# A change to a kernel

A Trainium2 kernel in raw Bass. Each change is traced through the code before it is run; then its result is given, and at the end why.

## The inputs

From the reference program:

~~~python
kernel_name = 'mk_macaron_d1_jaxref_r8_c119d0'
~~~

The reference program's inputs, by name, type and shape:

~~~text
L0_attn_hidden_states: float32 [4, 512, 256]
L0_attn_wq_a: float32 [256, 64]
L0_attn_q_a_norm_w: float32 [64]
L0_attn_wq_b: float32 [64, 2048]
L0_attn_wkv_a: float32 [256, 128]
L0_attn_kv_a_norm_w: float32 [64]
L0_attn_wkv_b: float32 [64, 2048]
L0_attn_wo: float32 [1024, 256]
L0_ffn_gate_kernel: float32 [256, 8]
L0_ffn_w0_kernel: float32 [8, 256, 512]
L0_ffn_w1_kernel: float32 [8, 256, 512]
L0_ffn_wo_kernel: float32 [8, 512, 256]
~~~

## The kernel

This version passes the check below. Parts that the changes do not touch are left out, as marked.

~~~python
import math
from contextlib import ExitStack, contextmanager
import numpy as np
import concourse.bass as bass
from concourse import mybir
F32 = mybir.dt.float32
F32R = mybir.dt.float32r
I32 = mybir.dt.int32
U32 = mybir.dt.uint32
ALU = mybir.AluOpType
ACT = mybir.ActivationFunctionType
AX = mybir.AxisListType
P = 128
B, S, D = 4, 512, 256
T = B * S
NT = T // P
GT = S // P
NG = NT // GT
KC = D // P
E, TOPK, MLP = 8, 2, 512
MC = MLP // P
REGION = T + P
TILES = (T * TOPK + E * (P - 1)) // P
SPARE = TILES - T * TOPK // P
ROW = D + 2
SKIP = 1 << 20
WEXP = 2 * KC * MLP + MC * D
WPIECE = WEXP // 3
NH, HD, ROPE = 16, 64, 64
HALF = ROPE // 2
PAIRS = NH // 2
SCALE = (HD + ROPE) ** -0.5
NPAIR = B * PAIRS
LN_EPS, RMS_EPS = 1e-5, 1e-6
# ... lines 35 to 41 left out
    low, high = max(math.floor(corr(fast)), 0), min(math.ceil(corr(slow)), ROPE - 1)
    if low == high:
        high = high + 0.001
# ... lines 45 to 49 left out
C_ID, C_UP, C_ONE = 0, P, 2 * P
C_IOTA = 3 * P
C_BASE = C_IOTA + E
C_J = C_BASE + E
C_STEP = C_J + TILES
C_HALF = C_STEP + NT
C_KCOS = C_HALF + NT
C_KSIN = C_KCOS + GT * HALF
C_COS = C_KSIN + GT * HALF
C_SIN = C_COS + S
C_ALL = C_SIN + S
def constants():
# ... lines 62 to 73 left out
    c[:, C_COS:C_SIN] = np.tile(cos.T, (4, 1))
    c[:, C_SIN:C_ALL] = np.tile(sin.T, (4, 1))
# ... lines 76 to 78 left out
    def __init__(self, eng, sem):
        self.eng, self.sem, self.done, self.it = eng, sem, 0, 0
        self.per = 0
    @contextmanager
    def loop(self, i, times, per):
        start = self.done
        self.it, self.per = i, per
        yield
        assert self.done - start == per, (self.done - start, per)
        self.it, self.per, self.done = 0, 0, start + times * per
    def step(self, ins):
        ins.then_inc(self.sem, 1)
        self.done += 1
    def settle(self):
        self.eng.wait_ge(self.sem, self.it * self.per + self.done)
def build(nc, x_in, wq_a, qn_w, wq_b, wkv_a, kvn_w, wkv_b, wo, gate, w0, w1, wout, const, ids_in, out):
    xs = nc.dram_tensor("rows_by_expert", [E * REGION + SPARE * P, ROW], F32, kind="Internal").ap()
    xd = nc.dram_tensor("x_after_moe", [T, D], F32, kind="Internal").ap()
    invd = nc.dram_tensor("inverse_sums", [NPAIR, 2 * S], F32, kind="Internal").ap()
    atd = nc.dram_tensor("attended_transposed", [B * PAIRS * P, S], F32, kind="Internal").ap()
    ctx = ExitStack()
    with ctx:
        def sb(name, shape, dt=F32):
            return ctx.enter_context(nc.sbuf_tensor(name, shape, dt))
        def sem(name):
            return ctx.enter_context(nc.semaphore(name))
        def sems(name, n):
            return [sem(f"{name}{k}") for k in range(n)]
        bank = [ctx.enter_context(nc.psum_tensor(f"bank{k}", [P, 512], F32)) for k in range(8)]
# ... lines 108 to 119 left out
        zrow = sb("empty_rows", [P, ROW])
# ... lines 121 to 134 left out
        def area(at, shape, parts=P):
            n = int(np.prod(shape))
            v = shared[0:parts, at:at + n]
            names = "abcd"[:len(shape)]
            return v.rearrange(f"p ({' '.join(names)}) -> p {' '.join(names)}", **dict(zip(names, shape)))
        def split_area(t, at, shape):
            n = int(np.prod(shape))
            names = "abcd"[:len(shape)]
            return t[:, at:at + n].rearrange(f"p ({' '.join(names)}) -> p {' '.join(names)}", **dict(zip(names, shape)))
# ... lines 144 to 222 left out
        raw, rawl, inv, att = ([area((5 + 2 * n + k) * S, [S]) for k in range(2)] for n in range(4))
        invT = area(13 * S, [P], 8)
        vcur = [split_area(split, par * 2 * GT * 3 * HD, [2, GT, 3 * HD]) for par in range(2)]
        o = 4 * GT * 3 * HD
        qh, ql = ([[split_area(split, o + (4 * k + 2 * par + hh) * S, [S]) for hh in range(2)] for par in range(2)]
                  for k in range(2))
# ... lines 229 to 237 left out
               area(o, [KC, S])]
        attl = [area(o + 1024 + k * PAIRS * S, [PAIRS, S]) for k in range(2)]
        const_in, x_in_sem = sem("const_in"), sems("x_group_in", NG)
        attw_in, xd_copied, spare_zeroed = sem("attw_in"), sem("xd_copied"), sem("spare_zeroed")
        zrow_ready = sem("zrow_ready")
        own_v, own_a, own_p = sem("own_v"), sem("own_a"), sem("own_p")
        veps_ready, rstd_ready = sems("veps_ready", 3), sems("rstd_ready", 3)
# ... lines 245 to 251 left out
        carry_ready, counts_psum, tables_ready, tails_zeroed = sems("carry_ready", 2), sems("counts_psum", 2), sems("tables_ready", 2), sems("tails_zeroed", 2)
# ... lines 253 to 268 left out
        wc_high, wc_low_due, wcur_ready = (sem(f"query_weights_{k}") for k in ("high", "low_due", "ready"))
        qa_psum, qb_psum, qz_psum = sem("qa_psum"), sem("qb_psum"), sem("qz_psum")
        ropeA_sb, ropeB_sb, rope_ready = sem("ropeA_sb"), sem("ropeB_sb"), sem("rope_ready")
        qz_high, qz_low, rope_high, rope_low = sem("qz_high"), sem("qz_low"), sem("rope_high"), sem("rope_low")
        v_filled, vcur_ready = sem("v_filled"), sem("values_ready")
        s_psum, max_ready, exp_ready = sem("s_psum"), sem("max_ready"), sem("exp_ready")
        pT_psum, pT_high, pT_low = sem("pT_psum"), sem("pT_high"), sem("pT_low")
        o_psum, raw_sb, raw_added = sem("o_psum"), sem("raw_sb"), sem("raw_added")
        pinv_ready, invT_psum, invT_sb, inv_stored = sem("pinv_ready"), sem("invT_psum"), sem("invT_sb"), sem("inv_stored")
        inv_in = sems("inv_in", 2)
        att_ready, att_stored = sem("att_ready"), sems("att_stored", 2)
        attl_in = sems("attl_in", 2)
        wo_psum, x2_ready, out_stored = sem("wo_psum"), sem("x2_ready"), sems("out_stored", 2)
        block = ctx.enter_context(nc.Block())
        def expert_steps(eng, step):
            step(0, 0)
            for k in (1, 2, 3):
                step(0, k)
            with eng.Fori(1, TILES // 3 - 1) as i:
                for k in (1, 2, 3):
                    step(i, k)
            for k in (1, 2):
                step(TILES // 3 - 1, k)
        def is_first(i, k):
            return isinstance(i, int) and (i, k) == (0, 0)
        def is_last(i, k):
            return isinstance(i, int) and 3 * i + k == TILES - 1
        @block.sync
        def _(sp):
# ... lines 298 to 300 left out
            for g in range(NG):
                sp.dma_start(xall[:, g * GT:(g + 1) * GT, :],
                             x_in[g].rearrange("(t p) d -> p t d", p=P)).then_inc(x_in_sem[g], 16)
            sp.dma_start(wproj[:, :, 0:2 * HD], wkv_a.rearrange("(c p) n -> p c n", p=P)).then_inc(attw_in, 16)
            sp.dma_start(wproj[:, :, 2 * HD:3 * HD], wq_a.rearrange("(c p) n -> p c n", p=P)).then_inc(attw_in, 16)
            sp.dma_start(norm_w[0:HD, 1:2], kvn_w.rearrange("(p a) -> p a", a=1)).then_inc(attw_in, 16)
# ... lines 307 to 309 left out
            sp.dma_start(stage_kv, wkv_b).then_inc(attw_in, 16)
            sp.dma_start(stage_o, wo.rearrange("(h v) n -> v h n", v=HD)).then_inc(attw_in, 16)
            def load_expert(f, e):
                to = wraw[:, bass.ds(e % 2, 1), :].rearrange("p a n -> p (a n)")
                for at, w, chunks, n in ((0, w0, KC, MLP), (KC * MLP, w1, KC, MLP), (2 * KC * MLP, wout, MC, D)):
                    sp.dma_start(to[:, at:at + chunks * n].rearrange("p (c n) -> p c n", c=chunks),
                                 w[bass.ds(e, 1)].rearrange("a (c p) n -> p (a c) n", p=P)).then_inc(w_in[f], 16)
            load_expert(0, 0)
            load_expert(0, 1)
            sp.dma_start(xd, x_in.rearrange("b s d -> (b s) d")).then_inc(xd_copied, 16)
            sp.wait_ge(zrow_ready, 2)
            for k in range(SPARE):
                at = E * REGION + k * P
                sp.dma_start(xs[at:at + P, :], zrow[:, :]).then_inc(spare_zeroed, 16)
            def moe(f):
                sp.wait_ge(tables_ready[f], 1)
                for e in range(E):
                    n = sp.value_load(cnt_i[0:1, e:e + 1], min_val=0, max_val=T)
                    sp.dma_start(xs[bass.ds(n + e * REGION, P), :], zrow[:, :]).then_inc(tails_zeroed[f], 16)
                if f == 0:
                    sp.wait_ge(spare_zeroed, 16 * SPARE)
                sp.wait_ge(tails_zeroed[f], 16 * E)
                for u in range(2):
                    sp.wait_ge(scattered[f][u], 16 * GT * TOPK * NG // 2)
                sp.wait_ge(wlo_ready[f], 3)
                sp.wait_ge(w_in[f], 2 * 48)
                load_expert(f, 2)
                def load_rows(t, v, again):
                    at = sp.value_load(row_tab[0:1, bass.ds(t, 1)], min_val=0, max_val=E * REGION + (SPARE - 1) * P)
                    if again:
                        sp.wait_ge(tag_sb[f], t - 2)
                    sp.dma_start(xslot[v], xs[bass.ds(at, P), :]).then_inc(slots_in[f][v], 16)
                load_rows(0, 0, False)
                load_rows(1, 1, False)
                def step(i, k):
                    t = i * 3 + k
                    if not isinstance(i, int) or t < TILES - 2:
                        load_rows(t + 2, (k + 2) % 3, not isinstance(i, int) or t > 0)
                    if is_first(i, k):
                        return
                    e = sp.value_load(load_tab[0:1, bass.ds(t, 1)], min_val=0, max_val=E - 2)
                    with sp.If(e > 0):
                        sp.wait_ge(wlo_ready[f], e * 3)
                        sp.wait_ge(w_in[f], e * 48 + 48)
                        load_expert(f, e + 1)
                expert_steps(sp, step)
                for v in range(3):
                    sp.wait_ge(added[f][v], 16 * TILES // 3)
# ... lines 358 to 363 left out
            def store(p, par, ready):
                at = sp.snap(p * P) if not isinstance(p, int) else p * P
                sp.wait_ge(att_ready, ready)
                sp.dma_start(atd[bass.ds(at, P), :], att[par]).then_inc(att_stored[par], 16)
# ... lines 368 to 402 left out
        def _(pool):
# ... lines 404 to 406 left out
            def root(n, at, count):
                nc.gpsimd.tensor_tensor(rstd[:, bass.ds(at, count)], veps[:, bass.ds(at, count)],
                                        minus_half[:, 0:count], ALU.pow).then_inc(rstd_ready[n], 1)
# ... lines 410 to 451 left out
            def load_weights(p, used):
                a = p % PAIRS if isinstance(p, int) else pool.snap(p % PAIRS)
                src = wpair[:, bass.ds(a, 1), :, :].rearrange("p a s n -> p (a s) n")
                if used is not None:
                    pool.wait_ge(qz_psum, used)
                nc.gpsimd.tensor_copy(wch, src).then_inc(wc_high, 1)
                pool.wait_ge(wc_high, p + 1)
                pool.sem_inc(wc_low_due, 1)
                nc.gpsimd.tensor_tensor(wcl, src, wch.bitcast(F32), ALU.subtract).then_inc(wcur_ready, 1)
            def load_values(p, par, used):
                if used is not None:
                    pool.wait_ge(o_psum, used)
                high, low = (src[:, bass.ds(p // PAIRS, 1), :, :] for src in (vh, vl))
                for k in range(2):
                    nc.gpsimd.tensor_copy(vcur[par][:, k, :, HD:2 * HD], high.rearrange("p a t n -> p (a t) n"))
                for at in (0, 2 * HD):
                    last = nc.gpsimd.tensor_copy(vcur[par][:, 0, :, at:at + HD], low.rearrange("p a t n -> p (a t) n"))
                last.then_inc(vcur_ready, 1)
            def rope_sum(p, last_used):
                if last_used:
                    pool.wait_ge(rope_low, p * 2)
                pool.wait_ge(ropeB_sb, p + 1)
                nc.gpsimd.tensor_tensor(rope, ropeA, ropeB, ALU.add).then_inc(rope_ready, 1)
            def rope_lower(p, par):
                pool.wait_ge(rope_high, p + 1)
                for hh in range(2):
                    rows_ = slice(hh * HD, (hh + 1) * HD)
                    if hh == 1:
                        pool.wait_ge(rope_low, p * 2 + 1)
                    nc.gpsimd.tensor_tensor(ql[par][hh][rows_], rope[rows_], qh[par][hh][rows_].bitcast(F32),
                                            ALU.subtract).then_inc(rope_low, 1)
                pool.wait_ge(rope_low, p * 2 + 2)
            def add_lower(p, par):
                pool.wait_ge(raw_sb, p * 2 + 2)
                nc.gpsimd.tensor_tensor(raw[par], raw[par], rawl[par], ALU.add).then_inc(raw_added, 1)
            def multiply(p, par, fills, stored):
                if stored is not None:
                    pool.wait_ge(att_stored[par], stored)
                pool.wait_ge(inv_in[par], fills * 32)
                pool.wait_ge(raw_added, p + 1)
                nc.gpsimd.tensor_tensor(att[par], raw[par], inv[par], ALU.mult).then_inc(att_ready, 1)
            pool.wait_ge(folded_w, 2)
            pool.wait_ge(wa_ready, 1)
# ... lines 495 to 503 left out
            load_weights(1, 1)
            rope_sum(0, False)
            rope_lower(0, 0)
            def pair(p, par, fills, stored, last=False):
                if not last:
                    rope_sum(p + 1, True)
                if fills is not None:
                    multiply(p - 2, par, fills, stored)
                if not last:
                    rope_lower(p + 1, 1 - par)
                    load_weights(p + 2, p + 2)
                    load_values(p + 1, 1 - par, None if p_is(p, 0) else p * 4)
                if not p_is(p, 0):
                    add_lower(p - 1, 1 - par)
            def p_is(p, n):
                return isinstance(p, int) and p == n
            pair(0, 0, None, None)
            pair(1, 1, None, None)
            pair(2, 0, 1, None)
            pair(3, 1, 1, None)
            pair(4, 0, 2, 16)
            with pool.Fori(0, NPAIR // 2 - 3) as i:
                for v in range(2):
                    pair(i * 2 + 5 + v, 1 - v, i + 2 + v, (i + 1 + v) * 16)
            pair(NPAIR - 1, 1, NPAIR // 2 - 1, (NPAIR // 2 - 2) * 16, last=True)
            multiply(NPAIR - 2, 0, NPAIR // 2, (NPAIR // 2 - 1) * 16)
            add_lower(NPAIR - 1, 1)
            multiply(NPAIR - 1, 1, NPAIR // 2, (NPAIR // 2 - 1) * 16)
# ... lines 532 to 543 left out
        def _(act):
# ... lines 545 to 552 left out
            def route(f, i, u):
                g = i * 2 + u
                xn_out(2 * f, g, u, xTr[f], logits_psum[f], True)
                act.wait_ge(diff_ready[f], g + 1)
                nc.scalar.activation(e2, diff, ACT.Exp).then_inc(e2_ready[f], 1)
# ... lines 558 to 578 left out
            def split_high(f, e, piece):
                par = e % 2
                nc.scalar.copy(whi[:, bass.ds(par * WEXP + piece * WPIECE, WPIECE)],
                               wraw[:, bass.ds(par, 1), piece * WPIECE:(piece + 1) * WPIECE]
                               .rearrange("p a n -> p (a n)")).then_inc(whi_ready[f], 1)
            def moe(f):
                def xt_high(t, v):
                    act.wait_ge(xt_psum[f], t + 1)
                    nc.scalar.copy(xTh[:, v, :, :].rearrange("p c n -> p (c n)"), bank[0][:, 0:D]).then_inc(xth_sb[f], 1)
                def it_high(t):
                    act.wait_ge(it_psum[f], t + 1)
                    nc.scalar.copy(interTh[:, :, :].rearrange("p c n -> p (c n)"), bank[6][:, :]).then_inc(ith_sb[f], 1)
                def step(i, k):
                    t = i * 3 + k
                    if is_first(i, k):
                        xt_high(0, 0)
                    else:
                        e = act.value_load(split_tab[0:1, bass.ds(t, 1)], min_val=0, max_val=E - 1)
                        it_high(t - 1)
                        with act.If(e > 0):
                            act.wait_ge(w_in[f], e * 48 + 48)
                            split_high(f, e, 0)
                    act.wait_ge(h0_psum[f], t + 1)
                    nc.scalar.activation(gated, bank[4][:, :], ACT.Silu).then_inc(silu_ready[f], 1)
                    if not is_last(i, k):
                        xt_high(t + 1, (k + 1) % 3)
                    if not is_first(i, k):
                        with act.If(e > 0):
                            split_high(f, e, 1)
                            act.wait_ge(y_psum[f], t)
                            split_high(f, e, 2)
                for e in range(2):
                    act.wait_ge(w_in[f], 48 * 2)
                    for piece in range(3):
                        split_high(f, e, piece)
                act.wait_ge(tables_ready[f], 1)
                expert_steps(act, step)
                it_high(TILES - 1)
# ... lines 617 to 628 left out
            def exp(s, k, par, first):
                act.wait_ge(max_ready, s + 1)
                if not first:
                    act.wait_ge(pT_psum, s - 1)
                nc.scalar.activation(prob[k % 2], bank[k % 4][:, :], ACT.Exp,
                                     bias=negmax[:, k % 8:k % 8 + 1],
                                     accum_out=psum[par][:, k % 8:k % 8 + 1]).then_inc(exp_ready, 1)
            def high_probs(p, k, first):
                act.wait_ge(pT_psum, p * 8 + k + 1)
                if k % 2 == 0 and not (first and k < 4):
                    act.wait_ge(o_psum, p * 4 + k // 2 - 1)
                nc.scalar.copy(pTh[k // 2 % 2][:, :, (k % 2) * P:(k % 2 + 1) * P],
                               bank[4 + k % 2][:, :].rearrange("p (c n) -> p c n", c=GT)).then_inc(pT_high, 1)
            def queries_latent(p, par):
                act.wait_ge(qz_psum, p + 1)
                nc.scalar.copy(qh[par][0][HD:P], bank[7][HD:P, :])
                nc.scalar.copy(qh[par][1][0:HD], bank[7][0:HD, :]).then_inc(qz_high, 1)
            def queries_rope(p, par):
                act.wait_ge(rope_ready, p + 1)
                nc.scalar.copy(qh[par][0][0:HD], rope[0:HD])
                nc.scalar.copy(qh[par][1][HD:P], rope[HD:P]).then_inc(rope_high, 1)
            def take_output(p, par, hh, first):
                rows_, low_rows = slice(hh * HD, (hh + 1) * HD), slice((1 - hh) * HD, (2 - hh) * HD)
                act.wait_ge(o_psum, p * 4 + hh * 2 + 2)
                if hh == 0 and not first:
                    act.wait_ge(att_ready, p - 1)
                nc.scalar.copy(raw[par][rows_], bank[6][rows_, :])
                nc.scalar.copy(rawl[par][rows_], bank[6][low_rows, :]).then_inc(raw_sb, 1)
            def take_inverse(p):
                act.wait_ge(invT_psum, p + 1)
                act.wait_ge(inv_stored, p * 16)
                nc.scalar.copy(invT, bank[7][0:8, 0:P]).then_inc(invT_sb, 1)
            def pair(p, par, first, second, last):
                for k in range(8):
                    s = p * 8 + k
                    if k == 2 and not first:
                        take_output(p - 1, 1 - par, 1, False)
                    if k == 6:
                        take_output(p, par, 0, first or second)
                    if not (last and k == 7):
                        exp(s + 1, k + 1, par if k < 7 else 1 - par, first and k < 1)
                    if k == 5 and not first:
                        take_inverse(p - 1)
                    high_probs(p, k, first)
                    if k == 2 and not last:
                        queries_latent(p + 1, 1 - par)
                    if k == 3 and not last:
                        queries_rope(p + 1, 1 - par)
            queries_latent(0, 0)
            queries_rope(0, 0)
            exp(0, 0, 0, True)
            pair(0, 0, True, False, False)
            pair(1, 1, False, True, False)
            pair(2, 0, False, False, False)
            with act.Fori(0, NPAIR // 2 - 2) as i:
                for v in range(2):
                    pair(i * 2 + 3 + v, 1 - v, False, False, False)
            pair(NPAIR - 1, 1, False, False, True)
            take_output(NPAIR - 1, 1, 1, False)
            take_inverse(NPAIR - 1)
            for i in range(NG // 2):
                for u in range(2):
# ... lines 691 to 694 left out
        def _(dve):
            own = Steps(dve, own_v)
            V = nc.vector
# ... lines 698 to 711 left out
            def ln_rows(n, x, at, g, u):
                for j in range(GT):
                    ins = V.tensor_scalar(rows[u][:, j, 0, 0:D], x[:, j, :],
                                          mv[:, bass.ds(at + j, 1), 0:1].rearrange("p a b -> p (a b)"),
                                          rstd[:, bass.ds(at + j, 1)], ALU.subtract, ALU.mult)
                ins.then_inc(xn_ready[n], 1)
# ... lines 718 to 817 left out
            def moe(f):
                def xt_low(t, v):
                    dve.wait_ge(xth_sb[f], t + 1)
                    V.tensor_tensor(xTl[:, v, :, :].rearrange("p c n -> p (c n)"), bank[0][:, 0:D],
                                    xTh[:, v, :, :].rearrange("p c n -> p (c n)").bitcast(F32), ALU.subtract).then_inc(xt_sb[f], 1)
                def it_low(t):
                    dve.wait_ge(ith_sb[f], t + 1)
                    V.tensor_tensor(interTl[:, :, :].rearrange("p c n -> p (c n)"), bank[6][:, :],
                                    interTh[:, :, :].rearrange("p c n -> p (c n)").bitcast(F32), ALU.subtract).then_inc(it_sb[f], 1)
                def multiply(t):
                    dve.wait_ge(h1_psum[f], t + 1)
                    dve.wait_ge(silu_ready[f], t + 1)
                    V.tensor_tensor(inter, gated, bank[5][:, :], ALU.mult).then_inc(inter_ready[f], 1)
                def keep_tag(t, i, k):
                    dve.wait_ge(added[f][k % 3], (i + k // 3) * 16)
                    V.tensor_copy(tag[k % 3].bitcast(I32), xslot[k % 3][:, D:ROW].bitcast(I32)).then_inc(tag_sb[f], 1)
                def scale(t, v):
                    dve.wait_ge(y_psum[f], t + 1)
                    dve.wait_ge(tag_sb[f], t + 1)
                    V.tensor_scalar(ysb[v], bank[7][:, 0:D], tag[v][:, 0:1], None, ALU.mult).then_inc(y_sb[f], 1)
                def step(i, k):
                    t = i * 3 + k
                    if is_first(i, k):
                        xt_low(0, 0)
                    else:
                        e = dve.value_load(split_tab[0:1, bass.ds(t, 1)], min_val=0, max_val=E - 1)
                        it_low(t - 1)
                    if not is_last(i, k):
                        xt_low(t + 1, (k + 1) % 3)
                    if not is_first(i, k):
                        with dve.If(e > 0):
                            split_low(f, e, 0)
                    multiply(t)
                    keep_tag(t, i, k)
                    if not is_first(i, k):
                        scale(t - 1, (k - 1) % 3)
                        with dve.If(e > 0):
                            split_low(f, e, 1)
                            split_low(f, e, 2)
                for e in range(2):
                    for piece in range(3):
                        split_low(f, e, piece)
                dve.wait_ge(tables_ready[f], 1)
                expert_steps(dve, step)
                it_low(TILES - 1)
                scale(TILES - 1, (TILES - 1) % 3)
# ... lines 864 to 926 left out
            def row_max(s, k):
                dve.wait_ge(s_psum, s + 1)
                V.tensor_reduce(negmax[:, k % 8:k % 8 + 1], bank[k % 4][:, :], AX.X, ALU.max, negate=True).then_inc(max_ready, 1)
            def ropes(p, which, first):
                if which == 0:
                    dve.wait_ge(qa_psum, p + 1)
                    if not first:
                        dve.wait_ge(rope_ready, p)
                    V.tensor_tensor(ropeA, bank[7][:, :], qcos, ALU.mult).then_inc(ropeA_sb, 1)
                else:
                    dve.wait_ge(qb_psum, p + 1)
                    V.tensor_tensor(ropeB, bank[7][:, :], qsin, ALU.mult).then_inc(ropeB_sb, 1)
            def latent_lower(p, par):
                dve.wait_ge(qz_high, p + 1)
                for hh, rows_ in ((0, slice(HD, P)), (1, slice(0, HD))):
                    last = V.tensor_tensor(ql[par][hh][rows_], bank[7][rows_, :], qh[par][hh][rows_].bitcast(F32), ALU.subtract)
                last.then_inc(qz_low, 1)
            def low_probs(p, k):
                dve.wait_ge(pT_high, p * 8 + k + 1)
                at = slice((k % 2) * P, (k % 2 + 1) * P)
                V.tensor_tensor(pTl[k // 2 % 2][:, :, at], bank[4 + k % 2][:, :].rearrange("p (c n) -> p c n", c=GT),
                                pTh[k // 2 % 2][:, :, at].bitcast(F32), ALU.subtract).then_inc(pT_low, 1)
            def invert_sums(p, par):
                dve.wait_ge(exp_ready, p * 8 + 8)
                V.reciprocal(pinv[par], psum[par]).then_inc(pinv_ready, 1)
            def pair(p, par, first, second, last):
                for k in range(8):
                    if not (last and k >= 6):
                        row_max(p * 8 + k + 2, k + 2)
                    low_probs(p, k)
                    if k == 3 and not first:
                        invert_sums(p - 1, 1 - par)
                    if k in (0, 1) and not last:
                        ropes(p + 1, k, False)
                    if k == 2 and not last:
                        latent_lower(p + 1, 1 - par)
            ropes(0, 0, True)
            ropes(0, 1, True)
            latent_lower(0, 0)
            row_max(0, 0)
            row_max(1, 1)
            pair(0, 0, True, False, False)
            pair(1, 1, False, True, False)
            pair(2, 0, False, False, False)
            with dve.Fori(0, NPAIR // 2 - 2) as i:
                for v in range(2):
                    pair(i * 2 + 3 + v, 1 - v, False, False, False)
            pair(NPAIR - 1, 1, False, False, True)
            invert_sums(NPAIR - 1, 1)
            own.step(V.memset(carry, 0.0))
            own.settle()
            for i in range(NG // 2):
                if True:
# ... lines 980 to 993 left out
        def _(pe):
# ... lines 995 to 1021 left out
            def counts(f):
                pe.wait_ge(carry_ready[f], NG)
                mm(bank[3][:, 0:E], ones, carry, start=True, stop=True).then_inc(counts_psum[f], 1)
            def moe(f):
                def xt(i, k):
                    t, v = i * 3 + k, k % 3
                    pe.wait_ge(slots_in[f][v], (i + k // 3 + 1) * 16)
                    pe.wait_ge(xt_sb[f], t)
                    for c in range(KC):
                        last = tr(bank[0][:, c * P:(c + 1) * P], xslot[v][:, c * P:(c + 1) * P], ident)
                    last.then_inc(xt_psum[f], 1)
                def product(b, xh, xl, at, first, last):
                    n = b.shape[1]
                    mm(b, xh, whi[:, bass.ds(at, n)], start=first, stop=False)
                    mm(b, xh, wlo[:, bass.ds(at, n)], start=False, stop=False)
                    return mm(b, xl, whi[:, bass.ds(at, n)], start=False, stop=last)
                def hidden(t, v, at, part):
                    b, signal = ((bank[4], h0_psum), (bank[5], h1_psum))[part]
                    if part == 0:
                        pe.wait_ge(xt_sb[f], t + 1)
                        pe.wait_ge(silu_ready[f], t)
                    else:
                        pe.wait_ge(inter_ready[f], t)
                    for c in range(KC):
                        last = product(b[:, :], xTh[:, v, c, :], xTl[:, v, c, :], at + (part * KC + c) * MLP,
                                       c == 0, c == KC - 1)
                    last.then_inc(signal[f], 1)
                def inner_transpose(t):
                    pe.wait_ge(inter_ready[f], t + 1)
                    pe.wait_ge(it_sb[f], t)
                    for c in range(MC):
                        last = tr(bank[6][:, c * P:(c + 1) * P], inter[:, c * P:(c + 1) * P], ident)
                    last.then_inc(it_psum[f], 1)
                def outer(t, at):
                    pe.wait_ge(it_sb[f], t + 1)
                    pe.wait_ge(y_sb[f], t)
                    for c in range(MC):
                        last = product(bank[7][:, 0:D], interTh[:, c, :], interTl[:, c, :],
                                       at + 2 * KC * MLP + c * D, c == 0, c == MC - 1)
                    last.then_inc(y_psum[f], 1)
                def expert_of(t):
                    return pe.value_load(exp_tab[0:1, bass.ds(t, 1)], min_val=0, max_val=E - 1)
                def step(i, k):
                    t = i * 3 + k
                    e = expert_of(t)
                    at = pe.snap((e % 2) * WEXP)
                    if not is_first(i, k):
                        before = pe.snap((expert_of(t - 1) % 2) * WEXP)
                        inner_transpose(t - 1)
                    pe.wait_ge(wlo_ready[f], e * 3 + 3)
                    hidden(t, k % 3, at, 0)
                    if not is_last(i, k):
                        xt(i, k + 1)
                    hidden(t, k % 3, at, 1)
                    if not is_first(i, k):
                        outer(t - 1, before)
                pe.wait_ge(tables_ready[f], 1)
                xt(0, 0)
                expert_steps(pe, step)
                inner_transpose(TILES - 1)
                outer(TILES - 1, pe.snap((expert_of(TILES - 1) % 2) * WEXP))
# ... lines 1083 to 1129 left out
                    last.then_inc(kT_psum, 1)
            def flat(v):
                return v.rearrange("p a n -> p (a n)")
            def queries(p, part, first=False, inverted=None):
                src = flat(cq[:, bass.ds(p // PAIRS, 1), :])
                if part == 0:
                    pe.wait_ge(wcur_ready, p + 1)
                    if not first:
                        pe.wait_ge(qz_low, p)
                    if inverted is not None:
                        pe.wait_ge(invT_sb, inverted)
                else:
                    pe.wait_ge((ropeA_sb, ropeB_sb)[part - 1], p + 1)
                mm(bank[7][:, :], wch[:, part, :], src, start=True, stop=False)
                mm(bank[7][:, :], wcl[:, part, :], src, start=False, stop=True)\
                    .then_inc((qa_psum, qb_psum, qz_psum)[part], 1)
            def scores(p, par, k):
                hh, qt = k // 4, k % 4
                if k == 0:
                    pe.wait_ge(rope_low, p * 2 + 2)
                    pe.wait_ge(qz_low, p + 1)
                high, low = (flat(t[:, bass.ds(p // PAIRS, 1), :]) for t in ((kEh, kOh)[hh], (kEl, kOl)[hh]))
                q_high, q_low = (t[par][hh][:, qt * P:(qt + 1) * P] for t in (qh, ql))
                mm(bank[k % 4][:, :], q_high, high, start=True, stop=False)
                mm(bank[k % 4][:, :], q_high, low, start=False, stop=False)
                mm(bank[k % 4][:, :], q_low, high, start=False, stop=True).then_inc(s_psum, 1)
            def transposed(p, k, first):
                s = p * 8 + k
                pe.wait_ge(exp_ready, s + 1)
                if not (first and k < 2):
                    pe.wait_ge(pT_low, s - 1)
                for c in range(GT):
                    last = tr(bank[4 + k % 2][:, c * P:(c + 1) * P], prob[k % 2][:, c * P:(c + 1) * P], ident)
                last.then_inc(pT_psum, 1)
            def attend(p, par, half, piece, first=False):
                hh, at = half // 2, slice((half % 2) * 2 * P, (half % 2 + 1) * 2 * P)
                if piece == 0:
                    if half == 0:
                        pe.wait_ge(vcur_ready, p + 1)
                    pe.wait_ge(pT_low, p * 8 + half * 2 + 2)
                    if half % 2 == 0 and not (first and half == 0):
                        pe.wait_ge(raw_sb, p * 2 + hh)
                cols = slice((1 - hh) * HD, (1 - hh) * HD + P)
                for c in (2 * piece, 2 * piece + 1):
                    mm(bank[6][:, at], vcur[par][:, 0, c, cols], pTh[half % 2][:, c, :], start=(c == 0), stop=False)
                    last = mm(bank[6][:, at], vcur[par][:, 1, c, cols], pTl[half % 2][:, c, :], start=False, stop=(c == GT - 1))
                if piece == 1:
                    last.then_inc(o_psum, 1)
            def inverse_transpose(p, par):
                pe.wait_ge(pinv_ready, p + 1)
                tr(bank[7][0:8, 0:P], pinv[par], ident).then_inc(invT_psum, 1)
            def pair(p, par, first, last):
                for k in range(8):
                    transposed(p, k, first)
                    if k < 6:
                        scores(p, par, k + 2)
                    elif not last:
                        scores(p + 1, 1 - par, k - 6)
                    if k > 1:
                        attend(p, par, k // 2 - 1, k % 2, first)
                    elif not first:
                        attend(p - 1, 1 - par, 3, k)
                    if k < 3 and not last:
                        queries(p + 1, k, inverted=None if k or (isinstance(p, int) and p < 2) else p - 1)
                    if k == 4 and not first:
                        if not last:
                            pe.wait_ge(qz_low, p + 2)
                        inverse_transpose(p - 1, 1 - par)
            pe.wait_ge(k_low, B)
            pe.wait_ge(v_filled, 1)
            for part in range(3):
                queries(0, part, True)
            scores(0, 0, 0)
            scores(0, 0, 1)
            pair(0, 0, True, False)
            pair(1, 1, False, False)
            pair(2, 0, False, False)
            with pe.Fori(0, NPAIR // 2 - 2) as i:
                for v in range(2):
                    pair(i * 2 + 3 + v, 1 - v, False, False)
            pair(NPAIR - 1, 1, False, True)
            pe.wait_ge(invT_sb, NPAIR - 1)
            inverse_transpose(NPAIR - 1, 1)
            for piece in range(2):
# ... lines 1214 to 1228 left out
_INS = ["L0_attn_hidden_states", "L0_attn_wq_a", "L0_attn_q_a_norm_w", "L0_attn_wq_b", "L0_attn_wkv_a",
        "L0_attn_kv_a_norm_w", "L0_attn_wkv_b", "L0_attn_wo", "L0_ffn_gate_kernel", "L0_ffn_w0_kernel",
        "L0_ffn_w1_kernel", "L0_ffn_wo_kernel"]
def kernel(**inputs):
# ... lines 1233 to 1238 left out
    args = [nc.dram_tensor(n, a.shape, mybir.dt.from_np(a.dtype), kind="ExternalInput").ap() for n, a in arrays.items()]
    out = nc.dram_tensor("out", (B, S, D), F32, kind="ExternalOutput").ap()
# ... lines 1241 to 1244 left out
~~~

## The check

Each version is built for the chip and then run in the instruction-level simulator with its race detector on. The run must end, and the outputs must be finite and agree with the reference within bounds. A version can fail by a data race, a semaphore race, a deadlock, NaN or inf, wrong values, a read of memory that it has not written, or a refusal by the build. The simulator fills memory that was never written with NaN and refuses most reads of bytes that still belong to an earlier tile.

## Change 1, to the kernel above

~~~diff
--- before.py
+++ after.py
@@ -238,7 +238,7 @@
                area(o, [KC, S])]
         attl = [area(o + 1024 + k * PAIRS * S, [PAIRS, S]) for k in range(2)]
         const_in, x_in_sem = sem("const_in"), sems("x_group_in", NG)
-        attw_in, xd_copied, spare_zeroed = sem("attw_in"), sem("xd_copied"), sem("spare_zeroed")
+        attw_in, xd_copied = sem("attw_in"), sem("xd_copied")
         zrow_ready = sem("zrow_ready")
         own_v, own_a, own_p = sem("own_v"), sem("own_a"), sem("own_p")
         veps_ready, rstd_ready = sems("veps_ready", 3), sems("rstd_ready", 3)
@@ -273,7 +273,7 @@
         v_filled, vcur_ready = sem("v_filled"), sem("values_ready")
         s_psum, max_ready, exp_ready = sem("s_psum"), sem("max_ready"), sem("exp_ready")
         pT_psum, pT_high, pT_low = sem("pT_psum"), sem("pT_high"), sem("pT_low")
-        o_psum, raw_sb, raw_added = sem("o_psum"), sem("raw_sb"), sem("raw_added")
+        o_psum, raw_sb, rawl_sb, raw_added = sem("o_psum"), sem("raw_sb"), sem("raw_low_sb"), sem("raw_added")
         pinv_ready, invT_psum, invT_sb, inv_stored = sem("pinv_ready"), sem("invT_psum"), sem("invT_sb"), sem("inv_stored")
         inv_in = sems("inv_in", 2)
         att_ready, att_stored = sem("att_ready"), sems("att_stored", 2)
@@ -289,6 +289,16 @@
                     step(i, k)
             for k in (1, 2):
                 step(TILES // 3 - 1, k)
+        def head_pairs(eng, pair):
+            for p in range(4):
+                pair(p, p % 2)
+            with eng.Fori(0, (NPAIR - 6) // 2) as i:
+                for v in range(2):
+                    pair(i * 2 + 4 + v, v)
+            for p in (NPAIR - 2, NPAIR - 1):
+                pair(p, p % 2)
+        def among(p, *these):
+            return isinstance(p, int) and p in these
         def is_first(i, k):
             return isinstance(i, int) and (i, k) == (0, 0)
         def is_last(i, k):
@@ -320,15 +330,13 @@
             sp.wait_ge(zrow_ready, 2)
             for k in range(SPARE):
                 at = E * REGION + k * P
-                sp.dma_start(xs[at:at + P, :], zrow[:, :]).then_inc(spare_zeroed, 16)
+                sp.dma_start(xs[at:at + P, :], zrow[:, :]).then_inc(tails_zeroed[0], 16)
             def moe(f):
                 sp.wait_ge(tables_ready[f], 1)
                 for e in range(E):
                     n = sp.value_load(cnt_i[0:1, e:e + 1], min_val=0, max_val=T)
                     sp.dma_start(xs[bass.ds(n + e * REGION, P), :], zrow[:, :]).then_inc(tails_zeroed[f], 16)
-                if f == 0:
-                    sp.wait_ge(spare_zeroed, 16 * SPARE)
-                sp.wait_ge(tails_zeroed[f], 16 * E)
+                sp.wait_ge(tails_zeroed[f], 16 * (E if f else E + SPARE))
                 for u in range(2):
                     sp.wait_ge(scattered[f][u], 16 * GT * TOPK * NG // 2)
                 sp.wait_ge(wlo_ready[f], 3)
@@ -462,11 +470,9 @@
                 if used is not None:
                     pool.wait_ge(o_psum, used)
                 high, low = (src[:, bass.ds(p // PAIRS, 1), :, :] for src in (vh, vl))
-                for k in range(2):
-                    nc.gpsimd.tensor_copy(vcur[par][:, k, :, HD:2 * HD], high.rearrange("p a t n -> p (a t) n"))
-                for at in (0, 2 * HD):
-                    last = nc.gpsimd.tensor_copy(vcur[par][:, 0, :, at:at + HD], low.rearrange("p a t n -> p (a t) n"))
-                last.then_inc(vcur_ready, 1)
+                nc.gpsimd.tensor_copy(vcur[par][:, :, :, HD:2 * HD], high.to_broadcast([P, 2, GT, HD]))
+                nc.gpsimd.tensor_copy(vcur[par][:, 0, :, :].rearrange("p t (n c) -> p t n c", n=3)[:, :, 0:3:2, :],
+                                      low.rearrange("p a t n -> p t a n").to_broadcast([P, GT, 2, HD])).then_inc(vcur_ready, 1)
             def rope_sum(p, last_used):
                 if last_used:
                     pool.wait_ge(rope_low, p * 2)
@@ -483,6 +489,7 @@
                 pool.wait_ge(rope_low, p * 2 + 2)
             def add_lower(p, par):
                 pool.wait_ge(raw_sb, p * 2 + 2)
+                pool.wait_ge(rawl_sb, p * 2 + 2)
                 nc.gpsimd.tensor_tensor(raw[par], raw[par], rawl[par], ALU.add).then_inc(raw_added, 1)
             def multiply(p, par, fills, stored):
                 if stored is not None:
@@ -504,28 +511,27 @@
             load_weights(1, 1)
             rope_sum(0, False)
             rope_lower(0, 0)
-            def pair(p, par, fills, stored, last=False):
+            def pair(p, par, half):
+                last = among(p, NPAIR - 1)
                 if not last:
                     rope_sum(p + 1, True)
-                if fills is not None:
-                    multiply(p - 2, par, fills, stored)
+                if not among(p, NPAIR - 2, NPAIR - 1):
+                    load_weights(p + 2, p + 2)
                 if not last:
                     rope_lower(p + 1, 1 - par)
-                    load_weights(p + 2, p + 2)
-                    load_values(p + 1, 1 - par, None if p_is(p, 0) else p * 4)
-                if not p_is(p, 0):
+                if not among(p, 0):
                     add_lower(p - 1, 1 - par)
-            def p_is(p, n):
-                return isinstance(p, int) and p == n
-            pair(0, 0, None, None)
-            pair(1, 1, None, None)
-            pair(2, 0, 1, None)
-            pair(3, 1, 1, None)
-            pair(4, 0, 2, 16)
-            with pool.Fori(0, NPAIR // 2 - 3) as i:
+                if not among(p, 0, 1):
+                    multiply(p - 2, par, half, None if among(p, 2, 3) else (half - 1) * 16)
+                if not last:
+                    load_values(p + 1, 1 - par, None if among(p, 0) else p * 4)
+            for p in range(4):
+                pair(p, p % 2, p // 2)
+            with pool.Fori(0, (NPAIR - 6) // 2) as i:
                 for v in range(2):
-                    pair(i * 2 + 5 + v, 1 - v, i + 2 + v, (i + 1 + v) * 16)
-            pair(NPAIR - 1, 1, NPAIR // 2 - 1, (NPAIR // 2 - 2) * 16, last=True)
+                    pair(i * 2 + 4 + v, v, i + 2)
+            for p in (NPAIR - 2, NPAIR - 1):
+                pair(p, p % 2, p // 2)
             multiply(NPAIR - 2, 0, NPAIR // 2, (NPAIR // 2 - 1) * 16)
             add_lower(NPAIR - 1, 1)
             multiply(NPAIR - 1, 1, NPAIR // 2, (NPAIR // 2 - 1) * 16)
@@ -641,50 +647,44 @@
                                bank[4 + k % 2][:, :].rearrange("p (c n) -> p c n", c=GT)).then_inc(pT_high, 1)
             def queries_latent(p, par):
                 act.wait_ge(qz_psum, p + 1)
-                nc.scalar.copy(qh[par][0][HD:P], bank[7][HD:P, :])
-                nc.scalar.copy(qh[par][1][0:HD], bank[7][0:HD, :]).then_inc(qz_high, 1)
+                for hh, rows_ in ((0, slice(HD, P)), (1, slice(0, HD))):
+                    nc.scalar.copy(qh[par][hh][rows_], bank[7][rows_, :]).then_inc(qz_high, 1)
             def queries_rope(p, par):
                 act.wait_ge(rope_ready, p + 1)
                 nc.scalar.copy(qh[par][0][0:HD], rope[0:HD])
                 nc.scalar.copy(qh[par][1][HD:P], rope[HD:P]).then_inc(rope_high, 1)
-            def take_output(p, par, hh, first):
-                rows_, low_rows = slice(hh * HD, (hh + 1) * HD), slice((1 - hh) * HD, (2 - hh) * HD)
+            def take_output(p, par, hh):
+                rows_ = slice(hh * HD, (hh + 1) * HD)
                 act.wait_ge(o_psum, p * 4 + hh * 2 + 2)
-                if hh == 0 and not first:
+                if hh == 0 and not among(p, 0, 1):
                     act.wait_ge(att_ready, p - 1)
-                nc.scalar.copy(raw[par][rows_], bank[6][rows_, :])
-                nc.scalar.copy(rawl[par][rows_], bank[6][low_rows, :]).then_inc(raw_sb, 1)
+                nc.scalar.copy(raw[par][rows_], bank[6][rows_, :]).then_inc(raw_sb, 1)
             def take_inverse(p):
                 act.wait_ge(invT_psum, p + 1)
                 act.wait_ge(inv_stored, p * 16)
                 nc.scalar.copy(invT, bank[7][0:8, 0:P]).then_inc(invT_sb, 1)
-            def pair(p, par, first, second, last):
+            def pair(p, par):
+                first, last = among(p, 0), among(p, NPAIR - 1)
                 for k in range(8):
                     s = p * 8 + k
                     if k == 2 and not first:
-                        take_output(p - 1, 1 - par, 1, False)
+                        take_output(p - 1, 1 - par, 1)
                     if k == 6:
-                        take_output(p, par, 0, first or second)
+                        take_output(p, par, 0)
                     if not (last and k == 7):
                         exp(s + 1, k + 1, par if k < 7 else 1 - par, first and k < 1)
+                    high_probs(p, k, first)
+                    if k == (3 if first else 1) and not last:
+                        queries_latent(p + 1, 1 - par)
+                    if k == (4 if first else 3) and not last:
+                        queries_rope(p + 1, 1 - par)
                     if k == 5 and not first:
                         take_inverse(p - 1)
-                    high_probs(p, k, first)
-                    if k == 2 and not last:
-                        queries_latent(p + 1, 1 - par)
-                    if k == 3 and not last:
-                        queries_rope(p + 1, 1 - par)
             queries_latent(0, 0)
             queries_rope(0, 0)
             exp(0, 0, 0, True)
-            pair(0, 0, True, False, False)
-            pair(1, 1, False, True, False)
-            pair(2, 0, False, False, False)
-            with act.Fori(0, NPAIR // 2 - 2) as i:
-                for v in range(2):
-                    pair(i * 2 + 3 + v, 1 - v, False, False, False)
-            pair(NPAIR - 1, 1, False, False, True)
-            take_output(NPAIR - 1, 1, 1, False)
+            head_pairs(act, pair)
+            take_output(NPAIR - 1, 1, 1)
             take_inverse(NPAIR - 1)
             for i in range(NG // 2):
                 for u in range(2):
@@ -936,11 +936,17 @@
                 else:
                     dve.wait_ge(qb_psum, p + 1)
                     V.tensor_tensor(ropeB, bank[7][:, :], qsin, ALU.mult).then_inc(ropeB_sb, 1)
-            def latent_lower(p, par):
-                dve.wait_ge(qz_high, p + 1)
-                for hh, rows_ in ((0, slice(HD, P)), (1, slice(0, HD))):
-                    last = V.tensor_tensor(ql[par][hh][rows_], bank[7][rows_, :], qh[par][hh][rows_].bitcast(F32), ALU.subtract)
-                last.then_inc(qz_low, 1)
+            def latent_lower(p, par, hh):
+                rows_ = (slice(HD, P), slice(0, HD))[hh]
+                dve.wait_ge(qz_high, p * 2 + 1 + hh)
+                V.tensor_tensor(ql[par][hh][rows_], bank[7][rows_, :], qh[par][hh][rows_].bitcast(F32),
+                                ALU.subtract).then_inc(qz_low, 1)
+            def take_output(p, par, hh):
+                rows_, low_rows = slice(hh * HD, (hh + 1) * HD), slice((1 - hh) * HD, (2 - hh) * HD)
+                dve.wait_ge(o_psum, p * 4 + hh * 2 + 2)
+                if hh == 0 and not among(p, 0, 1):
+                    dve.wait_ge(att_ready, p - 1)
+                V.tensor_copy(rawl[par][rows_], bank[6][low_rows, :]).then_inc(rawl_sb, 1)
             def low_probs(p, k):
                 dve.wait_ge(pT_high, p * 8 + k + 1)
                 at = slice((k % 2) * P, (k % 2 + 1) * P)
@@ -949,29 +955,34 @@
             def invert_sums(p, par):
                 dve.wait_ge(exp_ready, p * 8 + 8)
                 V.reciprocal(pinv[par], psum[par]).then_inc(pinv_ready, 1)
-            def pair(p, par, first, second, last):
+            def pair(p, par):
+                first, last = among(p, 0), among(p, NPAIR - 1)
                 for k in range(8):
+                    if k == 2 and not first:
+                        take_output(p - 1, 1 - par, 1)
+                    if k == 6:
+                        take_output(p, par, 0)
                     if not (last and k >= 6):
                         row_max(p * 8 + k + 2, k + 2)
                     low_probs(p, k)
-                    if k == 3 and not first:
+                    if first and k == 0:
+                        ropes(1, 0, False)
+                    if k == (1 if first else 0) and not last:
+                        ropes(p + 1, 1, False)
+                    if k in ((3, 4) if first else (2, 3)) and not last:
+                        latent_lower(p + 1, 1 - par, k - (3 if first else 2))
+                    if k == 4 and not first:
                         invert_sums(p - 1, 1 - par)
-                    if k in (0, 1) and not last:
-                        ropes(p + 1, k, False)
-                    if k == 2 and not last:
-                        latent_lower(p + 1, 1 - par)
+                    if k == 7 and not among(p, NPAIR - 2, NPAIR - 1):
+                        ropes(p + 2, 0, False)
             ropes(0, 0, True)
             ropes(0, 1, True)
-            latent_lower(0, 0)
+            latent_lower(0, 0, 0)
+            latent_lower(0, 0, 1)
             row_max(0, 0)
             row_max(1, 1)
-            pair(0, 0, True, False, False)
-            pair(1, 1, False, True, False)
-            pair(2, 0, False, False, False)
-            with dve.Fori(0, NPAIR // 2 - 2) as i:
-                for v in range(2):
-                    pair(i * 2 + 3 + v, 1 - v, False, False, False)
-            pair(NPAIR - 1, 1, False, False, True)
+            head_pairs(dve, pair)
+            take_output(NPAIR - 1, 1, 1)
             invert_sums(NPAIR - 1, 1)
             own.step(V.memset(carry, 0.0))
             own.settle()
@@ -1130,14 +1141,14 @@
                     last.then_inc(kT_psum, 1)
             def flat(v):
                 return v.rearrange("p a n -> p (a n)")
-            def queries(p, part, first=False, inverted=None):
+            def queries(p, part):
                 src = flat(cq[:, bass.ds(p // PAIRS, 1), :])
                 if part == 0:
                     pe.wait_ge(wcur_ready, p + 1)
-                    if not first:
-                        pe.wait_ge(qz_low, p)
-                    if inverted is not None:
-                        pe.wait_ge(invT_sb, inverted)
+                    if not among(p, 0):
+                        pe.wait_ge(qz_low, p * 2)
+                    if not among(p, 0, 1, 2):
+                        pe.wait_ge(invT_sb, p - 2)
                 else:
                     pe.wait_ge((ropeA_sb, ropeB_sb)[part - 1], p + 1)
                 mm(bank[7][:, :], wch[:, part, :], src, start=True, stop=False)
@@ -1147,7 +1158,7 @@
                 hh, qt = k // 4, k % 4
                 if k == 0:
                     pe.wait_ge(rope_low, p * 2 + 2)
-                    pe.wait_ge(qz_low, p + 1)
+                    pe.wait_ge(qz_low, p * 2 + 2)
                 high, low = (flat(t[:, bass.ds(p // PAIRS, 1), :]) for t in ((kEh, kOh)[hh], (kEl, kOl)[hh]))
                 q_high, q_low = (t[par][hh][:, qt * P:(qt + 1) * P] for t in (qh, ql))
                 mm(bank[k % 4][:, :], q_high, high, start=True, stop=False)
@@ -1169,6 +1180,7 @@
                     pe.wait_ge(pT_low, p * 8 + half * 2 + 2)
                     if half % 2 == 0 and not (first and half == 0):
                         pe.wait_ge(raw_sb, p * 2 + hh)
+                        pe.wait_ge(rawl_sb, p * 2 + hh)
                 cols = slice((1 - hh) * HD, (1 - hh) * HD + P)
                 for c in (2 * piece, 2 * piece + 1):
                     mm(bank[6][:, at], vcur[par][:, 0, c, cols], pTh[half % 2][:, c, :], start=(c == 0), stop=False)
@@ -1178,7 +1190,8 @@
             def inverse_transpose(p, par):
                 pe.wait_ge(pinv_ready, p + 1)
                 tr(bank[7][0:8, 0:P], pinv[par], ident).then_inc(invT_psum, 1)
-            def pair(p, par, first, last):
+            def pair(p, par):
+                first, last = among(p, 0), among(p, NPAIR - 1)
                 for k in range(8):
                     transposed(p, k, first)
                     if k < 6:
@@ -1189,25 +1202,23 @@
                         attend(p, par, k // 2 - 1, k % 2, first)
                     elif not first:
                         attend(p - 1, 1 - par, 3, k)
-                    if k < 3 and not last:
-                        queries(p + 1, k, inverted=None if k or (isinstance(p, int) and p < 2) else p - 1)
+                    if first and k < 2:
+                        queries(1, k)
+                    if k == (2 if first else 0) and not last:
+                        queries(p + 1, 2)
                     if k == 4 and not first:
                         if not last:
-                            pe.wait_ge(qz_low, p + 2)
+                            pe.wait_ge(qz_low, p * 2 + 4)
                         inverse_transpose(p - 1, 1 - par)
+                    if k >= 6 and not among(p, NPAIR - 2, NPAIR - 1):
+                        queries(p + 2, k - 6)
             pe.wait_ge(k_low, B)
             pe.wait_ge(v_filled, 1)
             for part in range(3):
-                queries(0, part, True)
+                queries(0, part)
             scores(0, 0, 0)
             scores(0, 0, 1)
-            pair(0, 0, True, False)
-            pair(1, 1, False, False)
-            pair(2, 0, False, False)
-            with pe.Fori(0, NPAIR // 2 - 2) as i:
-                for v in range(2):
-                    pair(i * 2 + 3 + v, 1 - v, False, False)
-            pair(NPAIR - 1, 1, False, True)
+            head_pairs(pe, pair)
             pe.wait_ge(invT_sb, NPAIR - 1)
             inverse_transpose(NPAIR - 1, 1)
             for piece in range(2):
~~~

### Trace

1. The hunks, in order:
- `spare_zeroed` goes; its 7 DMAs count on `tails_zeroed[0]`.
- `rawl_sb` is new; helpers `head_pairs` and `among` are new.
- `load_values` becomes two broadcast copies into `vcur`.
- `add_lower` gains a `rawl_sb` wait.
- Pool `pair` is reordered: sum, weights, lower, add, multiply, values.
- ACT: `qz_high` rises twice per pair, the `rawl` copy leaves, `take_inverse` and the query copies move.
- DVE: `latent_lower` is split by `hh`, `take_output` is new, the ropes move.
- PE: `queries` waits are rewritten, part 2 sits at k=0 and parts 0 and 1 of pair p+2 at k=6 and 7; `attend` gains a wait.

2. Zeroing. TILES = (4096 + 1016) // 128 = 39 and SPARE = 7. For f = 0 the wait is 16 * 15 = 240, the sum of all increments from 7 spare and 8 tail DMAs. Can a partial mix meet it? No: only the full total reaches 240. For f = 1 it is 128 on its own semaphore. Scatter is left out; no printed line waits elsewhere on `tails_zeroed`.

3. `load_values`. The target `vcur[par][:, :, :, HD:2 * HD]` is [128, 2, 4, 64], and `high`, [128, 1, 4, 64], is broadcast to it. The second target splits 192 into 3 x 64 and takes `0:3:2`, columns 0–63 and 128–191, shape [128, 4, 2, 64]; `low` becomes [128, 4, 1, 64] and repeats. The bytes equal the old four copies. Partitions stay in dim 0 and the operands are SBUF, so GpSimd may access them. The buffer's last reader is `attend(p - 1, half 3)`, covered by `o_psum >= 4p`.

4. Trip counts. `head_pairs` gives 0..3, then Fori 13 times with p = 4..29, then 30 and 31. Parity `v` matches p. Pool's `half` is p // 2: p = 4 gives fills 2, stored 16; p = 6 gives 3 and 32; p = 31 gives 15 and 224. The old calls gave the same numbers. `load_weights(p + 2)` now stops at 31; the old extra load for 32 had no printed consumer.

5. Bank 7 order on PE for a middle pair p = 10: k=0 `queries(11, 2)`, k=4 `inverse_transpose(9)`, k=6 `queries(12, 0)`, k=7 `queries(12, 1)`. Each overwrite needs its previous reader done.
- `queries(11, 2)` waits `ropeB_sb >= 12`, the DVE read of part 1.
- The inverse waits `qz_low >= 24`: two increments for each of pairs 0..11, so both halves of 11 are done. The DVE half waits `qz_high` 23 then 24, so ACT's reads are done too.
- `queries(12, 0)` waits `qz_low >= 24` and `invT_sb >= 10`, which is `take_inverse(9)`.
- `queries(12, 1)` waits `ropeA_sb >= 13`.
For q = 2 the `invT_sb` wait is absent; at pair 0 k=6 no inverse has been made. For q = 3 it is 1, following `inverse_transpose(0)` at pair 1 k=4.

6. The tail: pair 30 issues no further queries, so does `inverse_transpose(30)` in pair 31 overwrite bank 7 before ACT took inverse 29? ACT takes it at pair 30 k=5, before `exp(248)` at k=7. PE waits `exp_ready >= 249` in `transposed(31, 0)`, and the Trainium skill's tensor-engine page gives ScalarE a strict FIFO. The final inverse has `pe.wait_ge(invT_sb, NPAIR - 1)`. Ordered.

7. Is there a cycle at the new k=0 and k=7 placements? PE pair p k=7 blocks on `ropeA_sb` from DVE k=7. DVE there needs scores(p+1, 1), issued earlier in the same PE step, and `low_probs(p, 7)`, fed by ACT after `transposed(p, 7)`, also earlier. ACT k=7 needs `row_max` of DVE k=6. `ropes(p + 2, 0)` needs `rope_ready >= p + 2`, from Pool's first act in pair p, fed by `ropeB_sb` at DVE k=0. PE k=0 blocks on `ropes(p + 1, 1)`, behind `row_max(8p + 2)` and `low_probs(p, 0)`; `scores(p, 2)` and `transposed(p, 0)` precede it. No cycle.

8. Pair 0: queries(1, 0), (1, 1), (1, 2) at k=0, 1, 2; DVE `ropes(1, 0)` and `ropes(1, 1)` at k=0, 1. ACT copies the latent part at k=3, rope at k=4; DVE lowers at 3 and 4. PE k=6 `scores(1, 0)` needs `qz_low >= 4` and `rope_low >= 4`. Pool's `load_weights(2, 2)` needs `qz_psum >= 2`, met at PE k=2, so `rope_lower(1)` follows. `queries(2, 0)` finds `wcur_ready >= 3`. These all precede.

9. Weight buffer: `wch` has one copy. `load_weights(p + 2)` waits `qz_psum >= p + 2`, the end of `queries(p + 1, 2)`; `queries(p + 2, 0)` waits `wcur_ready >= p + 3`. Moving the load ahead of `rope_lower` needs only PE k=0 (k=2 in pair 0), which does not depend on `rope_lower(p + 1)`.

10. Bank 6 now has two readers. For hh=0 ACT reads partitions 0–63 and DVE 64–127; for hh=1 they swap. Is simultaneous reading a collision? The skill's PSUM page reports that different quadrants of one bank run clean, and the halves are quadrants {0, 1} and {2, 3}. Could ACT's hh=1 read meet DVE's late hh=0 read? `attend` half 2 waits both `raw_sb` and `rawl_sb >= 2p + 1` before PE writes, so no `o_psum` for hh=1 can appear first. Bank 7's overlapping `queries_latent` hh=1 and `latent_lower` hh=0 likewise use opposite halves.

11. `rawl` hazards. DVE writes `rawl[par]` after `att_ready >= p - 1`, i.e. multiply(p-2), which follows `add_lower(p - 2)`. The reader, `add_lower`, waits `rawl_sb >= 2p + 2`, both halves written. Does DVE k=6 waiting on `att_ready` jam? Pool's pair p needs ACT k=3, both outputs of p-1 at k=2, and the inverse of p-2 taken in pair p-1; all are earlier. The copy is F32 PSUM to SBUF, 64 partitions starting at 0 or 64.

12. `psum` and `pinv`: `invert_sums(p - 1)` moves to DVE k=4. `psum[1 - par]` is next written by `exp` at ACT k=7, after `max_ready` from DVE k=6. `ropeA` is rewritten only after `rope_ready` shows the sum read; `ropeB` follows that wait on DVE. `qh` for p+1 is written after `qz_psum >= p + 2`, behind `scores(p - 1, 7)` on PE.

13. SP's inverse and store loop is partly left out. Its counts see the same increments on `invT_sb`, `att_ready` and `inv_stored`, and multiply(p-2) needs no later inverse.

14. The riskiest new access is DVE's concurrent read of bank 6 beside ACT; it closes with `pe.wait_ge(rawl_sb, p * 2 + hh)` and the disjoint quadrants. No fault was found in the printed lines. What stays open is the acceptance of the broadcast views and the unseen lines. The forecast is a pass.

Verdict before the run: it passes the check (chance of passing: 85 in 100).

### Result

The version deadlocked.

~~~text
DeadlockException: Deadlock detected!
simulate(): machine quiescent with 27 timeline(s) still parked — deadlock:
  core 0 I-11190: parked on SemWait { wait: SyncWait { sync_type: semaphore, id: 243, ant_name: Some("invT_sb"), wait_mode: sem_ge_reg, wait_value: None, wait_reg: Some("SP_tmp_867") }, receive_overhead_ns: 0 }
  core 0 I-2130: parked on SemWait { wait: SyncWait { sync_type: semaphore, id: 238, ant_name: Some("raw_sb"), wait_mode: sem_ge_imm, wait_value: Some(64), wait_reg: None }, receive_overhead_ns: 8 }
  core 0 I-3498: parked on SemWait { wait: SyncWait { sync_type: semaphore, id: 237, ant_name: Some("o_psum"), wait_mode: sem_ge_imm, wait_value: Some(128), wait_reg: None }, receive_overhead_ns: 8 }
  core 0 I-5762: parked on SemWait { wait: SyncWait { sync_type: semaphore, id: 237, ant_name: Some("o_psum"), wait_mode: sem_ge_imm, wait_value: Some(128), wait_reg: None }, receive_overhead_ns: 7 }
  core 0 I-9579: parked on SemWait { wait: SyncWait { sync_type: semaphore, id: 241, ant_name: Some("pinv_ready"), wait_mode: sem_ge_imm, wait_value: Some(32), wait_reg: None }, receive_overhead_ns: 29 }
[cut]
~~~

## Trying a fix

The message shows two waits for `o_psum` 128 (`31 * 4 + 1 * 2 + 2`), a wait for `pinv_ready` 32, a wait for `raw_sb` 64 and one for `invT_sb`; the rest is cut. The first two are the final `take_output(NPAIR - 1, 1, 1)` on ACT and on DVE. PE stands in `inverse_transpose(NPAIR - 1, 1)`, ahead of the last `for piece in range(2)`, which likely attends half 3 and raises `o_psum` to 128. DVE would raise `pinv_ready` to 32 in `invert_sums(NPAIR - 1, 1)`, but change 1 put its `take_output` in front. Each engine waits for the other; Pool and, likely, SP wait behind them. The repair can make the sums' inverse independent of that output. Swapping DVE's two tail calls does so and leaves PE's order alone.

~~~diff
--- before.py
+++ after.py
@@ -983,6 +983,6 @@
             row_max(1, 1)
             head_pairs(dve, pair)
+            invert_sums(NPAIR - 1, 1)
             take_output(NPAIR - 1, 1, 1)
-            invert_sums(NPAIR - 1, 1)
             own.step(V.memset(carry, 0.0))
             own.settle()
~~~

`invert_sums(NPAIR - 1, 1)` needs only `exp_ready` 256, reached within pair 31, so PE can transpose and go on to the last attend, which frees both `take_output` calls, then `add_lower(31)`. Counts and buffers stay as they were. `pinv[1]` was last read by the inverse of pair 29, long before. The remaining risk is a race or a wait in the left-out output phase that the deadlock hid; a pass is likely. Chance of passing: 90 in 100.

The patched version passed the check.

The run confirms the cause: with `invert_sums(NPAIR - 1, 1)` ahead of `take_output(NPAIR - 1, 1, 1)` the check passes, though the patched version was not run on a chip. The swap cures the fault and adds no wait. It undoes no line's purpose; the last `rawl` copy merely queues behind the reciprocal. That the last piece loop attends half 3 was a guess at left-out lines; the printed pairs raise `o_psum` 127 times (3 in pair 0, 4 in each of the other 31), so the 128th must come from left-out lines. If the guess holds, issuing that loop before PE's last `inverse_transpose` is another possible mend; it was not run.

## Why change 1 failed

An engine's waits run in its program order, as the code's queues show: a blocked wait holds back every signal behind it. Before the change DVE's tail held no wait on `o_psum`, so the `pinv_ready` that PE's last transpose waits for did not depend on the last output. By the code's semaphores a chip would hang too (not run); the Trainium skill's hang page names unsatisfiable waits as a cause.

The trace in hindsight. Step 6 is where it missed the fault. Its "The final inverse has `pe.wait_ge(invT_sb, NPAIR - 1)`. Ordered." holds for bank 7, but it did not follow the wait inside the next call, `pe.wait_ge(pinv_ready, p + 1)`, to its producer in DVE's new tail. Step 7 searched for cycles only around the pair steps, and step 12 checked `invert_sums` only at k=4. Step 11 tested DVE's `take_output` at k=6 but not the added call after `head_pairs(dve, pair)`.

Within a pair, `attend(p - 1, 1 - par, 3, k)` runs at k=0 and 1 and the inverse at k=4. PE's tail puts the inverse before the piece loop, so DVE's order of output before sums, safe inside the pairs, is not safe after them. Step 14's forecast of a pass was false, and the access it called the riskiest, DVE's read of bank 6 beside ACT, was not the fault: the patched version keeps it and passes.

To carry over. When a change adds a wait to an engine's queue, trace the code before and after the loop as well as its body: for each new wait, find its producer and check that the producer's engine does not first wait, directly or through other engines, on work queued behind that wait.
